# A change to a kernel

A Trainium2 kernel in raw Bass. Each change is traced through the code before it is run; then its result is given, and at the end why.

## The inputs

From the reference program:

~~~python
kernel_name = 'mk_metaformer_d1_conv_nchw384_r4_fc019b'
~~~

The reference program's inputs, by name, type and shape:

~~~text
x: float32 [1, 96, 48, 48]
L0_conv_w_qkv: float32 [288, 96]
L0_conv_b_qkv: float32 [288]
L0_conv_w_dw: float32 [288, 1, 3, 3]
L0_conv_b_dw: float32 [288]
L0_conv_w_proj: float32 [96, 96]
L0_conv_b_proj: float32 [96]
L0_conv_temperature: float32 [8, 1, 1]
L0_conv_a1: float32 [1]
L0_conv_a2: float32 [1]
L0_conv_a3: float32 [1]
L0_conv_a4: float32 [1]
L0_ffn_gate_w: float32 [96, 4]
L0_ffn_gate_b: float32 [4]
L0_ffn_w1: float32 [4, 96, 384]
L0_ffn_b1: float32 [4, 384]
L0_ffn_w2: float32 [4, 384, 96]
L0_ffn_b2: float32 [4, 96]
~~~

## The kernel

This version passes the check below. Parts that the changes do not touch are left out, as marked.

~~~python
import concourse.bass as bass
from concourse import mybir
from contextlib import ExitStack
F32 = mybir.dt.float32
F32R = mybir.dt.float32r
BF16 = mybir.dt.bfloat16
I32 = mybir.dt.int32
ALU = mybir.AluOpType
ACT = mybir.ActivationFunctionType
AX = mybir.AxisListType
C = 96
C1 = C + 1
IMG = 48
TOK = IMG * IMG
POOL = IMG // 2
PIX = POOL * POOL
PAD = POOL + 2
HEADS = 8
DH = C // HEADS
KEEP = (DH // 2, DH * 2 // 3, DH * 3 // 4, DH * 4 // 5)
CUTS = tuple(sorted(set(KEEP)))
NK = len(CUTS)
E = 4
HID = 4 * C
HT = HID // 128
NH = E * HT
BR = 5
BPX = BR * POOL
BLOCKS = (BPX,) * 4 + (PIX - 4 * BPX,)
NB = len(BLOCKS)
PH = 4
CH = PH * BPX
NT = NB * PH
NPAIR = NH // 2
LAG = 2
HB = 3
BANK = 512
HP = PIX // 2
TB = PIX // C
COLS = NB * CH
XW = C + E
P_QKV = 0
P_PROJ = P_QKV + 3 * C
P_PG = P_PROJ + C
P_PN = P_PG + E
P_GATE = P_PN + C1
P_DW = P_GATE + E
P_BDW = P_DW + 27
P_TEMP = P_BDW + 3
P_A = P_TEMP + 1
P_B2 = P_A + 4
P_END = P_B2 + E
K_ID = 0
K_BLK = K_ID + 128
K_THR = K_BLK + C
K_CEN = K_THR + DH * DH
K_GTHR = K_CEN + C
K_BG = K_GTHR + E * E
K_END = K_BG + E
S_RSQ = 0
S_NEG = S_RSQ + NT
S_EPS1 = S_NEG + NT
S_EPS2 = S_EPS1 + NT
S_GUARD = S_EPS2 + NT
S_END = S_GUARD + 1
LN1_GROUPS = (0, PH, 2 * PH, NT)
XT_PIECES = (0, 4, 8, 14, NT)
Q, K, V = 0, 1, 2
QKV_ORDER = ((Q, 0), (K, 0), (V, 0), (Q, 1), (K, 1), (V, 1), (Q, 2), (Q, 3), (K, 2), (Q, 4), (K, 3), (K, 4),
             (V, 2), (V, 3), (V, 4))
QKV_BANKS = (0, 1, 2, 6, 7)
QK_TURNS = {Q: (1, 2), K: (0, 5)}
XG_FIRST = 12
V_EARLY = 5
WHOLE = (0, 1, 2, 3)
KEPT = 4
R_MAGIC = 1596536000.0
R_C0 = 1.6056
R_K = 0.375 ** 0.5
IDLE_START = 18
def projected(g, c):
    return QKV_ORDER.index((g, c)) + 1
def owner(k):
    return ((0, 1, 2, 0) if k < 3 * PH else (1, 1, 2, 2))[k % PH]
def owner2(k):
    return (0, 1, 2, 0)[k % PH]
def owned(k, who, of):
    return sum(of(i) == who for i in range(k + 1))
def splits(n):
    return sum(i not in WHOLE for i in range(n + 1))
def finished(q):
    return tuple(e for e in range(E) if (HT * e + HT - 1) // 2 == q)
def build(nc, x, xt, par, b1, w1, w2, const, scratch, out):
    ctx = ExitStack()
    with ctx:
        def sb(name, shape, dt=F32):
            return ctx.enter_context(nc.sbuf_tensor(name, shape, dt))
        def sem(name):
            return ctx.enter_context(nc.semaphore(name))
        psum = ctx.enter_context(nc.psum_tensor("psum", [128, 8 * BANK], F32))
        def bank(b, rows=C, cols=BANK, at=0):
            return psum[0:rows, b * BANK + at:b * BANK + at + cols]
        xs = sb("xs", [C, COLS])
        pars = sb("pars", [C1, P_END])
        cst = sb("cst", [128, K_END])
        ident = cst[:, K_ID:K_ID + 128]
# ... lines 107 to 117 left out
        g1 = sb("g1", [C, E])
# ... lines 119 to 126 left out
        qkc = sb("qkc", [C, 2 * PIX])
        qkt = sb("qkt", [C, 2 * PIX])
        vc = sb("vc", [C, PIX])
        nbias = sb("nbias", [C, 1])
        warm = sb("warm", [C, 1])
        sqj = sb("sqj", [C, PIX])
        ssq = sb("ssq", [C, 3])
        rn = {n: sb("rn_" + n, [C, 2]) for n in ("v", "nv", "s", "t", "u", "y", "z", "w", "r")}
        rkc = sb("rkc", [C, 1])
        aw = sb("aw", [C, NK])
        rblk = sb("rblk", [C, C])
        sc_blk = sb("sc_blk", [C, C])
        sc = sb("sc", [C, DH])
        nmax = sb("nmax", [C, 1])
        ex = sb("ex", [C, DH])
        dif = sb("dif", [C, DH * DH])
# ... lines 143 to 152 left out
        gs = sb("gs", [BPX, NT * E])
        gm = sb("gm", [BPX, NT])
        gth = sb("gth", [BPX, NT * E])
# ... lines 156 to 162 left out
        gate_t = sb("gate_t", [NT * E, BPX])
        gb = sb("gb", [C, (NB - 1) * E * CH])
        hf = sb("hf", [128, HB * 2 * CH])
        h_hi = sb("h_hi", [128, HB * 2 * CH], F32R)
        h_lo = sb("h_lo", [128, HB * 2 * CH], F32R)
        y0 = pooled
        xt_in = [sem(f"xt_in{i}") for i in range(len(XT_PIECES) - 1)]
        x_in, par_in, ident_in, cst_in, w1_in, w2_in = (
            sem(n) for n in ("x_in", "par_in", "ident_in", "cst_in", "w1_in", "w2_in"))
# ... lines 172 to 174 left out
        g1_done, g1_copied, g2_done, g2_copied = (sem(n) for n in ("g1_done", "g1_copied", "g2_done", "g2_copied"))
# ... lines 176 to 179 left out
        turned, xn_ready = sem("turned"), sem("xn_ready")
        qkv_done, pool_done = sem("qkv_done"), sem("pool_done")
        vconv_done, v_half = sem("vconv_done"), sem("v_half")
        kconv_done, k_ready, q_first, q_tap, v_first, v_tap = (
            sem(n) for n in ("kconv_done", "k_ready", "q_first", "q_tap", "v_first", "v_tap"))
        aw_copied, aw_set = sem("aw_copied"), sem("aw_set")
        q_squared, k_squared, rk_done, spread_done = (
            sem(n) for n in ("q_squared", "k_squared", "rk_done", "spread_done"))
        qkt_done, qkt_copied, qt_copied, score_done = (
            sem(n) for n in ("qkt_done", "qkt_copied", "qt_copied", "score_done"))
        nmax_done, exp_done, att_ready, att_turned, att_copied = (
            sem(n) for n in ("nmax_done", "exp_done", "att_ready", "att_turned", "att_copied"))
        xg_done = sem("xg_done")
# ... lines 193 to 199 left out
        gs_done, tanh_done, gate_done, gate_turned, gate_copied, gate_out = (
            sem(n) for n in ("gs_done", "tanh_done", "gate_done", "gate_turned", "gate_copied", "gate_out"))
        gb_in = [sem(f"gb_in{c}") for c in range(NB)]
        l1_done, gelu_done, h_split, l2_done = (sem(n) for n in ("l1_done", "gelu_done", "h_split", "l2_done"))
        y0_done, kept_gated, y_gated = sem("y0_done"), sem("kept_gated"), sem("y_gated")
        acc = [sem(f"acc{c}") for c in range(NB)]
        out_done = sem("out_done")
        block = ctx.enter_context(nc.Block())
# ... lines 208 to 218 left out
        def half(ap, b, base=0):
            return ap[:, base + b * HP:base + (b + 1) * HP]
        def cols(ap, c, n=CH):
            return ap[:, c * n:(c + 1) * n]
        def phases(ap, c):
            return ap.rearrange("p (y n) -> p y n", y=PH)[:, :, 0:BLOCKS[c]]
        def block_of(ap, c):
            return phases(cols(ap, c), c)
        def out_of(b, c, rows=C):
            return phases(bank(b, rows, CH), c)
# ... lines 229 to 231 left out
        def pair_of(ap, n):
            return cols(ap, n % HB, 2 * CH).rearrange("p (j y n) -> p j y n", j=2, y=PH)[:, :, :, 0:BLOCKS[n // NPAIR]]
# ... lines 234 to 237 left out
        def turn_bank(c):
            return (3, 5)[c % 2]
# ... lines 240 to 248 left out
        def _(sp):
            for i, (a, b) in enumerate(zip(XT_PIECES, XT_PIECES[1:])):
                sp.dma_start(xte[:, a * C:b * C], xt[:, a * C:b * C]).then_inc(xt_in[i], 16)
            sp.dma_start(xs[:, :], x).then_inc(x_in, 16)
            sp.dma_start(w1s[0:C, :].rearrange("p (e h) -> p e h", e=E),
                         w1.rearrange("e d h -> d e h")).then_inc(w1_in, 16)
            sp.dma_start(w1s[C:C1, :], b1).then_inc(w1_in, 16)
            sp.dma_start(w2s[:, :].rearrange("p (j d) -> p j d", d=C),
                         w2.rearrange("e (t p) d -> p (e t) d", p=128)).then_inc(w2_in, 16)
            sp.wait_ge(gate_copied, 1)
            sp.dma_start(scratch, gate_t[:, :]).then_inc(gate_out, 16)
            sp.wait_ge(gate_out, 16)
            for c in range(NB):
                rows = scratch[c * PH * E:(c + 1) * PH * E, :].rearrange("a b -> (a b)")
                sp.dma_start(spread_gates(c), rows.unsqueeze(0).broadcast_to([C, E * CH])).then_inc(gb_in[c], 16)
            for c in range(NB):
                sp.wait_ge(acc[c], E + 1)
                sp.dma_start(out[:, c * CH:(c + 1) * CH], cols(xs, c)).then_inc(out_done, 16)
            sp.wait_ge(out_done, 16 * NB)
# ... lines 268 to 273 left out
            def normalise(k, src, done):
                pool.tensor_scalar(xnt[:, k * C:(k + 1) * C], src[:, k * C:(k + 1) * C], rs["r"][:, k:k + 1],
                                   rs["nmr"][:, k:k + 1], ALU.mult, ALU.add).then_inc(done[2], 1)
# ... lines 277 to 319 left out
        def _(act):
# ... lines 321 to 324 left out
            def normalise(k, src, done):
                act.activation(xnt[:, k * C:(k + 1) * C], src[:, k * C:(k + 1) * C], ACT.Identity,
                               scale=rs["r"][:, k:k + 1], bias=rs["nmr"][:, k:k + 1]).then_inc(done[1], 1)
            def take(c):
                act.wait_ge(turned, c + 1)
                act.activation(block_of(xn, c)[0:C], out_of(turn_bank(c), c), ACT.Copy).then_inc(xn_ready, 1)
# ... lines 331 to 333 left out
            act.wait_ge(ln1_rstd, 1)
            normalise(1, xte, normed)
            take(0)
            act.wait_ge(g1_done, 1)
            act.activation(g1[:, :], bank(4, cols=E, at=NT * E), ACT.Copy).then_inc(g1_copied, 1)
            act.wait_ge(ln1_rstd, 2)
            normalise(5, xte, normed)
            take(1)
            act.wait_ge(g2_done, 1)
            act.activation(pars[0:C1, P_PG:P_PG + E], bank(4, rows=C1, cols=E, at=NT * E), ACT.Copy).then_inc(
                g2_copied, 1)
            act.wait_ge(ln1_rstd, 3)
            normalise(9, xte, normed)
            normalise(12, xte, normed)
# ... lines 348 to 364 left out
            def turn_copy(g, b, at):
                act.wait_ge(qkt_done, at)
                act.activation(half(qkt, b, g * PIX), bank(QK_TURNS[g][b], cols=HP), ACT.Copy).then_inc(qkt_copied, 1)
# ... lines 368 to 388 left out
            act.wait_ge(k_squared, 1)
            act.activation(sqj[:, :], qkc[:, 0:PIX], ACT.Square, accum_out=ssq[:, 0:1]).then_inc(q_squared, 1)
            turn_copy(K, 0, 1)
            k_evict(1)
            act.wait_ge(q_squared, 1)
            k_square(1)
            turn_copy(Q, 1, 3)
            turn_copy(K, 1, 4)
            act.wait_ge(nmax_done, 1)
            act.activation(ex[:, :], sc[:, :], ACT.Exp, scale=rn["r"][:, 0:1], bias=nbias[:, 0:1]).then_inc(exp_done, 1)
            act.activation(warm[:, :], ssq[:, 0:1], ACT.Gelu)
            act.wait_ge(go_one, 1)
            def attended(b, i, j):
# ... lines 402 to 411 left out
            def take2(c):
                act.wait_ge(turned2, c + 1)
                act.activation(block_of(xn_hi, c)[0:C], out_of(turn_bank2(c), c), ACT.Copy).then_inc(xn2_hi, 1)
            def gelu(n):
                act.wait_ge(l1_done, n + 1)
                if n >= HB:
                    act.wait_ge(l2_done, 2 * (n - HB + 1))
                src = two_banks(n % 2 * 2, n // NPAIR)
                if n not in WHOLE:
                    act.activation(pair_of(h_hi, n), src, ACT.Gelu)
                act.activation(pair_of(hf, n), src, ACT.Gelu).then_inc(gelu_done, 1)
            def keep(e):
                act.wait_ge(l2_done, HT * (e + 1))
                act.activation(cols(y0, e), bank(4 + e % 2, cols=CH), ACT.Identity,
                               bias=pars[0:C, P_B2 + e:P_B2 + e + 1]).then_inc(y0_done, 1)
# ... lines 427 to 430 left out
            p_copy(1)
            gelu(0)
            gelu(1)
            act.wait_ge(ln2_rstd, 2)
            for k in range(PH, NT):
                if owner2(k) == 1:
                    normalise(k, x2t, normed2)
            gelu(2)
            take2(1)
            take2(2)
            act.wait_ge(gs_done, 1)
            act.activation(gth[:, :], gs[:, :], ACT.Tanh, scale=0.5).then_inc(tanh_done, 1)
            gelu(3)
            keep(0)
            gelu(4)
            keep(1)
            take2(3)
            act.wait_ge(gate_turned, 1)
            act.activation(gate_t[:, :], bank(7, NT * E, BPX), ACT.Copy).then_inc(gate_copied, 1)
            gelu(5)
            gelu(6)
            keep(2)
            take2(4)
            gelu(7)
            keep(3)
            for n in range(8, NB * NPAIR):
                gelu(n)
        @block.vector
        def _(dve):
            marks = [0]
            def mark(ins):
                marks[0] += 1
                ins.then_inc(dve_chain, 1)
                return marks[0]
            def need(n):
                dve.wait_ge(dve_chain, n)
            def rsqrt(b, z, rows, v, guard, op):
                at = {n: b[n][:, z] for n in b}
                n_cols = z.stop - z.start
                const = lambda of: steps[0:rows, of:of + n_cols]
# ... lines 471 to 491 left out
                n = mark(dve.scalar_tensor_tensor(at["w"], at["z"], 10 * R_K / 3, at["z"], ALU.add, ALU.mult))
                yield
                need(n)
                n = mark(dve.scalar_tensor_tensor(at["r"], at["w"], 5 * R_K * R_K, at["s"], ALU.add, ALU.mult))
                yield
                need(n)
            def moments(z, which):
                return mv[:, :].rearrange("p (t k) -> p t k", k=2)[:, z, which]
            def less_mean(z, done):
# ... lines 501 to 509 left out
            def normalise(k, src, done):
                dve.tensor_scalar(xnt[:, k * C:(k + 1) * C], src[:, k * C:(k + 1) * C], mv[:, 2 * k:2 * k + 1],
                                  rs["r"][:, k:k + 1], ALU.subtract, ALU.mult).then_inc(done[0], 1)
# ... lines 513 to 582 left out
                dve.scalar_tensor_tensor(o, tap(V, t, 1), w, o, ALU.mult, ALU.add).then_inc(v_tap, 1)
            for t in range(1, V_EARLY + 1):
                v_add_tap(t)
            dve.wait_ge(qkt_done, 2)
            dve.tensor_copy(half(qkt, 0), bank(QK_TURNS[Q][0], cols=HP)).then_inc(qt_copied, 1)
            dve.wait_ge(k_squared, 2)
            need(mark(dve.tensor_tensor(ssq[:, 1:2], ssq[:, 1:2], ssq[:, 2:3], ALU.add)))
            for _ in rsqrt(rn, slice(1, 2), C, ssq[:, 1:2], S_GUARD, ALU.max):
                pass
            dve.tensor_copy(rkc[:, :], rn["r"][:, 1:2]).then_inc(rk_done, 1)
            blk = cst[0:C, K_BLK:K_BLK + C]
            dve.wait_ge(cst_in, 16)
            dve.wait_ge(q_squared, 1)
            q_norm = rsqrt(rn, slice(0, 1), C, ssq[:, 0:1], S_GUARD, ALU.max)
            next(q_norm)
            dve.wait_ge(spread_done, 1)
            n = mark(dve.scalar_tensor_tensor(rblk[:, :], bank(6, cols=C), pars[0:C, P_TEMP:P_TEMP + 1], blk, ALU.mult,
                                              ALU.mult))
            next(q_norm)
            need(n)
            dve.wait_ge(score_done, 1)
            n = mark(dve.tensor_tensor(sc_blk[:, :], bank(3, cols=C), rblk[:, :], ALU.mult))
            next(q_norm)
            need(n)
            n = mark(dve.tensor_reduce(sc[:, :], sc_blk[:, :].rearrange("p (h d) -> p d h", d=DH), AX.X, ALU.add))
            next(q_norm)
            need(n)
            n_max = mark(dve.tensor_reduce(nmax[:, :], sc[:, :], AX.X, ALU.max, negate=True))
            sq3 = lambda t: t.rearrange("p (i j) -> p i j", j=DH)
            other = sc[:, :].unsqueeze(1).broadcast_to([C, DH, DH])
            own = sc[:, :].unsqueeze(2).broadcast_to([C, DH, DH])
            n = mark(dve.tensor_tensor(sq3(dif[:, :]), other, own, ALU.subtract))
            next(q_norm)
            next(q_norm)
            need(n)
            n = mark(dve.tensor_tensor(dif[:, :], dif[:, :], cst[0:C, K_THR:K_THR + DH * DH], ALU.is_gt))
            for _ in q_norm:
                pass
            need(n_max)
            dve.tensor_tensor(nbias[:, :], nmax[:, :], rn["r"][:, 0:1], ALU.mult).then_inc(nmax_done, 1)
            need(n)
            need(mark(dve.tensor_reduce(rank[:, :], sq3(dif[:, :]), AX.X, ALU.add)))
            dve.wait_ge(exp_done, 1)
            for i, cut in enumerate(CUTS):
# ... lines 627 to 643 left out
            def add_x(c):
                dve.wait_ge(x2p_done, 1 if c == 0 else 2)
                p = bank(7, BPX, C, at=c * XW).unsqueeze(1).broadcast_to([BPX, PH, C])
                dve.tensor_tensor(cols(x2t, c, PH * C).rearrange("p (y n) -> p y n", y=PH), p,
                                  cols(xte, c, PH * C).rearrange("p (y n) -> p y n", y=PH),
                                  ALU.add).then_inc(x2t_added, 1)
            def stats2(k):
                dve.wait_ge(x2t_added, k // PH + 1)
                dve.bn_stats(stats[:, k * 6:(k + 1) * 6], x2t[:, k * C:(k + 1) * C]).then_inc(ln2_stats, 1)
# ... lines 653 to 655 left out
            def low2(c):
                dve.wait_ge(xn2_hi, c + 1)
                dve.tensor_tensor(block_of(xn_lo, c)[0:C], out_of(turn_bank2(c), c),
                                  block_of(xn_hi, c)[0:C].bitcast(F32), ALU.subtract).then_inc(xn2_lo, 1)
# ... lines 660 to 672 left out
            stats2(4)
            stats2(5)
            low2(0)
            stats2(6)
            stats2(7)
            add_x(2)
            for k in range(8, 12):
                stats2(k)
            xg = bank(4, BPX, NT * E).rearrange("p (c y e) -> p c y e", c=NB, y=PH)
            pg = bank(7, BPX, NB * XW).rearrange("p (c n) -> p c n", c=NB)[:, :, C:XW].unsqueeze(2).broadcast_to(
                [BPX, NB, PH, E])
            dve.wait_ge(xg_done, 1)
            gs4 = gs[:, :].rearrange("p (c y e) -> p c y e", c=NB, y=PH)
            gs_sum = mark(dve.tensor_copy(gs4, xg))
            add_x(3)
            add_x(4)
            need(gs_sum)
            dve.tensor_tensor(gs4, pg, gs4, ALU.add).then_inc(gs_read, 1)
            for k in range(12, NT):
                stats2(k)
            for k in range(PH, NT):
                n = moments2(k)
# ... lines 695 to 715 left out
            n = mark(dve.tensor_tensor(by_pair, by_pair, thr, ALU.is_gt))
            need(n)
            n = mark(dve.tensor_reduce(grank[:, :], g4, AX.X, ALU.add))
            low2(1)
            low2(2)
            dve.wait_ge(tanh_done, 1)
            n = mark(dve.tensor_scalar(gden[:, :], gth[:, :], -1.0, 1.0, ALU.mult, ALU.add))
            mark(dve.tensor_scalar(gnum[:, :], gth[:, :], 1.0, None, ALU.add))
# ... lines 724 to 732 left out
            def add_residual(c):
                p = pr[:, c * BPX:c * BPX + BLOCKS[c]].unsqueeze(1).broadcast_to([C, PH, BLOCKS[c]])
                dve.tensor_tensor(block_of(xs, c), block_of(xs, c), p, ALU.add).then_inc(acc[c], 1)
            def split(n):
                if n in WHOLE:
                    return
                dve.wait_ge(gelu_done, n + 1)
                dve.tensor_tensor(pair_of(h_lo, n), pair_of(hf, n), pair_of(h_hi, n).bitcast(F32),
                                  ALU.subtract).then_inc(h_split, 1)
            def weigh(c, e):
                dve.wait_ge(gb_in[c], 16)
                g = c * E + e
                if g < KEPT:
# ... lines 746 to 757 left out
                    dve.wait_ge(y_gated, g - KEPT + 1)
                dve.wait_ge(acc[c], e + 1)
                dve.tensor_tensor(block_of(xs, c), block_of(xs, c), phases(slot(g), c), ALU.add).then_inc(acc[c], 1)
            dve.wait_ge(x_in, 16)
            dve.wait_ge(xg_done, 1)
            dve.wait_ge(proj_copied, 2)
            split(4)
            low2(3)
            add_residual(0)
            split(5)
            for c in range(1, NB):
                add_residual(c)
            last = NB * NPAIR - 1
            for n in range(NPAIR, last + 1):
                c, p = divmod(n, NPAIR)
                split(n)
                if n == 6:
                    low2(4)
                d, q = divmod(n - LAG, NPAIR)
                for e in finished(q) if d else ():
                    weigh(d, e)
# ... lines 779 to 789 left out
        def _(pe):
            def idle(n, b):
                for _ in range(n):
                    pe.matmul(bank(b, 128), idle_b[:, 0:128], idle_b[:, :], start=True, stop=True)
# ... lines 794 to 799 left out
            def turn(c):
                if c >= 2:
                    pe.wait_ge(xn_ready, c - 1)
                n = BLOCKS[c]
                for y in range(PH):
                    k = c * PH + y
                    pe.wait_ge(normed[owner(k)], owned(k, owner(k), owner))
                    ins = pe.transpose(bank(turn_bank(c), cols=n, at=y * BPX), xnt[0:n, k * C:(k + 1) * C],
                                       ident[0:n, 0:n])
                ins.then_inc(turned, 1)
            def x_scores(a, b):
                for k in range(a, b):
                    ins = pe.matmul(bank(4, BPX, E, at=k * E), xs[:, k * BPX:(k + 1) * BPX], g1[:, :], start=True,
                                    stop=True)
                return ins
# ... lines 815 to 826 left out
            def v_convolve(t):
                if t == 0:
                    pe.wait_ge(pool_done, projected(V, NB - 1))
                pe.wait_ge(diag_set, 9 + t + 1)
                ins = pe.matmul(bank(7, cols=HP), diag[:, (9 + t) * C:(10 + t) * C], tap(V, t, 0), start=(t == 0),
                                stop=(t == 8))
                if t == 8:
                    ins.then_inc(vconv_done, 1)
            def project_qkv(n):
                g, c = QKV_ORDER[n]
                pe.wait_ge(xn_ready, c + 1)
                if n >= 5:
                    pe.wait_ge(pool_done, n - 4)
                pe.matmul(out_of(QKV_BANKS[n % 5], c), pars[0:C1, P_QKV + g * C:P_QKV + (g + 1) * C], block_of(xn, c),
                          start=True, stop=True).then_inc(qkv_done, 1)
            pe.wait_ge(idle_set, 1)
            idle(IDLE_START, 3)
            pe.wait_ge(ident_in, 16)
            turn(0)
            idle(2, 0)
            pe.wait_ge(cst_in, 16)
            pe.wait_ge(par_in, 32)
            pe.matmul(bank(4, cols=E, at=NT * E), cst[0:C, K_CEN:K_CEN + C], pars[0:C, P_GATE:P_GATE + E], start=True,
                      stop=True).then_inc(g1_done, 1)
            pe.wait_ge(xn_left, 1)
            pe.wait_ge(xn_right, 1)
            for n in range(3):
                project_qkv(n)
            turn(1)
            pe.wait_ge(g1_copied, 1)
            pe.matmul(bank(4, rows=C1, cols=E, at=NT * E), pars[0:C, P_PN:P_PN + C1], g1[:, :], start=True,
                      stop=True).then_inc(g2_done, 1)
            for n in range(3, 6):
                project_qkv(n)
            pe.wait_ge(g2_copied, 1)
            pe.wait_ge(x_in, 16)
            x_scores(0, XG_FIRST)
            pe.wait_ge(xn_ready, 2)
            idle(2, 3)
            turn(2)
            idle(2, 5)
            turn(3)
            project_qkv(6)
            turn(4)
# ... lines 871 to 874 left out
            def turn_pixels(g, b):
                for t in range(TB // 2):
                    at = g * PIX + b * HP + t * C
                    ins = pe.transpose(bank(QK_TURNS[g][b], cols=C, at=t * C), qkc[:, at:at + C], ident[0:C, 0:C])
                ins.then_inc(qkt_done, 1)
            def scores(j):
                return pe.matmul(bank(3, cols=C), qkt[:, j * C:(j + 1) * C], qkt[:, PIX + j * C:PIX + (j + 1) * C],
                                 start=(j == 0), stop=(j == TB - 1))
# ... lines 883 to 886 left out
            pe.wait_ge(pool_done, projected(V, 2))
            turn_pixels(Q, 0)
            turn_pixels(Q, 1)
            pe.wait_ge(k_ready, 2)
            turn_pixels(K, 1)
            pe.wait_ge(qt_copied, 1)
            pe.wait_ge(qkt_copied, 1)
            for j in range(TB // 2):
                scores(j)
            pe.wait_ge(qkt_copied, 3)
            for j in range(TB // 2, TB):
                ins = scores(j)
            ins.then_inc(score_done, 1)
            v_convolve(0)
            pe.wait_ge(rk_done, 1)
            pe.wait_ge(pool_done, projected(V, 3))
            pe.matmul(bank(6, cols=C), rkc[:, :].broadcast_to([C, C]), ident[0:C, 0:C], start=True,
                      stop=True).then_inc(spread_done, 1)
            for t in range(1, 9):
                v_convolve(t)
            pe.wait_ge(att_ready, 1)
            pe.transpose(bank(3, cols=C, at=128), att_blk[:, :], ident[0:C, 0:C]).then_inc(att_turned, 1)
            idle(2, 2)
            pe.wait_ge(v_half, 1)
            pe.wait_ge(att_copied, 1)
            pe.matmul(bank(0, cols=HP), att_t[:, :], half(vc, 0), start=True, stop=True).then_inc(av_done, 1)
            idle(2, 2)
            def project(c):
                return pe.matmul(bank(7, BPX, XW, at=c * XW), go[:, c * BPX:(c + 1) * BPX], pars[:, P_PROJ:P_PROJ + XW],
                                 start=True, stop=True)
            def turn2(c):
                if c == 1:
                    pe.wait_ge(proj_copied, 2)
                if c == 2:
                    pe.wait_ge(gs_read, 1)
                if c >= 3:
                    pe.wait_ge(xn2_lo, c - 1)
                if c == 4:
                    pe.wait_ge(gate_copied, 1)
                n = BLOCKS[c]
                for y in range(PH):
                    k = c * PH + y
                    pe.wait_ge(normed2[owner2(k)], owned(k, owner2(k), owner2))
                    ins = pe.transpose(bank(turn_bank2(c), cols=n, at=y * BPX), xnt[0:n, k * C:(k + 1) * C],
                                       ident[0:n, 0:n])
                ins.then_inc(turned2, 1)
            pe.wait_ge(go_done, 1)
            project(0).then_inc(x2p_done, 1)
            x_scores(XG_FIRST, NT).then_inc(xg_done, 1)
            pe.wait_ge(v_tap, 8)
            pe.matmul(bank(1, cols=HP), att_t[:, :], half(vc, 1), start=True, stop=True).then_inc(av_done, 1)
            idle(3, 2)
            pe.wait_ge(go_done, 3)
            pe.wait_ge(att_copied, 1)
            pe.wait_ge(spread_done, 1)
# ... lines 942 to 945 left out
            for c in range(1, NB):
                ins = project(c)
            ins.then_inc(x2p_done, 1)
            idle(5, 2)
            turn2(0)
            idle(3, 2)
            def first(n):
                c, p = divmod(n, NPAIR)
                if n == 1:
                    pe.wait_ge(proj_copied, 1)
                if n >= 2:
                    pe.wait_ge(gelu_done, n - 1)
                if p == 0:
                    pe.wait_ge(xn2_hi, c + 1)
                for j in (2 * p, 2 * p + 1):
                    w = slice(j * 128, (j + 1) * 128)
                    ins = three(out_of(2 * (n % 2) + j % 2, c, 128), w1_hi[:, w], w1_lo[:, w], block_of(xn_hi, c),
                                block_of(xn_lo, c), low=(xn2_lo, c + 1) if j == 0 else None)
                ins.then_inc(l1_done, 1)
            def output_free(g):
                if g == 0:
                    pe.wait_ge(gs_read, 1)
                if g < 2:
                    return
                if g - 2 < KEPT:
                    pe.wait_ge(y0_done, g - 1)
                else:
                    pe.wait_ge(y_gated, g - 2 - KEPT + 1)
            def second(n):
                c, p = divmod(n, NPAIR)
                if n in WHOLE:
                    pe.wait_ge(gelu_done, n + 1)
                else:
                    pe.wait_ge(w_lo, 2 * E)
                    pe.wait_ge(h_split, splits(n))
                for j in (2 * p, 2 * p + 1):
                    e, t = divmod(j, HT)
                    if t == 0:
                        output_free(c * E + e)
                    o = out_of(4 + e % 2, c)
                    w = slice(j * C, (j + 1) * C)
                    if n in WHOLE:
                        ins = pe.matmul(o, w2s[:, w], pair_of(hf, n)[:, j % 2], start=(t == 0), stop=(t == HT - 1))
                    else:
                        ins = three(o, w2_hi[:, w], w2_lo[:, w], pair_of(h_hi, n)[:, j % 2], pair_of(h_lo, n)[:, j % 2],
                                    start=(t == 0), stop=(t == HT - 1))
                    ins.then_inc(l2_done, 1)
            pe.wait_ge(w_lo, E)
            pe.wait_ge(w2_in, 16)
            pe.wait_ge(hl_rows, 2)
            for n in range(NB * NPAIR):
                first(n)
                if n == 3:
                    turn2(1)
                    turn2(2)
                if n == 4:
                    turn2(3)
                if n == 5:
                    pe.wait_ge(gate_done, 1)
                    pe.wait_ge(xn2_lo, 3)
                    pe.transpose(bank(7, NT * E, BPX), gate[:, :], ident[0:BPX, 0:BPX]).then_inc(gate_turned, 1)
                if n == 6:
                    turn2(4)
                if n >= LAG:
                    second(n - LAG)
            for n in range(NB * NPAIR - LAG, NB * NPAIR):
                second(n)
def _constants(gate_b):
# ... lines 1014 to 1022 left out
def kernel(x, L0_conv_w_qkv, L0_conv_b_qkv, L0_conv_w_dw, L0_conv_b_dw, L0_conv_w_proj, L0_conv_b_proj,
# ... lines 1024 to 1058 left out
    args = [nc.dram_tensor(n, a.shape, mb.dt.float32, kind="ExternalInput").ap() for n, a in arrays.items()]
    scratch = nc.dram_tensor("gates", (NT * E, BPX), mb.dt.float32, kind="Internal").ap()
    out = nc.dram_tensor("out", (C, COLS), mb.dt.float32, kind="ExternalOutput").ap()
# ... lines 1062 to 1067 left out
~~~

## The check

Each version is built for the chip and then run in the instruction-level simulator with its race detector on. The run must end, and the outputs must be finite and agree with the reference within bounds. A version can fail by a data race, a semaphore race, a deadlock, NaN or inf, wrong values, a read of memory that it has not written, or a refusal by the build. The simulator fills memory that was never written with NaN and refuses most reads of bytes that still belong to an earlier tile.

## Change 1, to the kernel above

~~~diff
--- before.py
+++ after.py
@@ -62,28 +62,28 @@
 S_EPS1 = S_NEG + NT
 S_EPS2 = S_EPS1 + NT
 S_GUARD = S_EPS2 + NT
-S_END = S_GUARD + 1
+S_END = S_GUARD + 2
 LN1_GROUPS = (0, PH, 2 * PH, NT)
 XT_PIECES = (0, 4, 8, 14, NT)
 Q, K, V = 0, 1, 2
 QKV_ORDER = ((Q, 0), (K, 0), (V, 0), (Q, 1), (K, 1), (V, 1), (Q, 2), (Q, 3), (K, 2), (Q, 4), (K, 3), (K, 4),
              (V, 2), (V, 3), (V, 4))
 QKV_BANKS = (0, 1, 2, 6, 7)
-QK_TURNS = {Q: (1, 2), K: (0, 5)}
-XG_FIRST = 12
+QK_TURNS = {Q: (1, 2), K: (0, 0)}
+XG_CUTS = (0, 12, 15, 17, NT)
 V_EARLY = 5
 WHOLE = (0, 1, 2, 3)
 KEPT = 4
 R_MAGIC = 1596536000.0
 R_C0 = 1.6056
 R_K = 0.375 ** 0.5
-IDLE_START = 18
+IDLE_START = 16
 def projected(g, c):
     return QKV_ORDER.index((g, c)) + 1
 def owner(k):
     return ((0, 1, 2, 0) if k < 3 * PH else (1, 1, 2, 2))[k % PH]
 def owner2(k):
-    return (0, 1, 2, 0)[k % PH]
+    return ((0, 1, 2, 0) if k < 2 * PH else (1, 2, 1, 2) if k < 3 * PH else (0, 1, 2, 2))[k % PH]
 def owned(k, who, of):
     return sum(of(i) == who for i in range(k + 1))
 def splits(n):
@@ -127,12 +127,11 @@
         qkc = sb("qkc", [C, 2 * PIX])
         qkt = sb("qkt", [C, 2 * PIX])
         vc = sb("vc", [C, PIX])
-        nbias = sb("nbias", [C, 1])
+        rqt = sb("rqt", [C, 1])
         warm = sb("warm", [C, 1])
         sqj = sb("sqj", [C, PIX])
         ssq = sb("ssq", [C, 3])
         rn = {n: sb("rn_" + n, [C, 2]) for n in ("v", "nv", "s", "t", "u", "y", "z", "w", "r")}
-        rkc = sb("rkc", [C, 1])
         aw = sb("aw", [C, NK])
         rblk = sb("rblk", [C, C])
         sc_blk = sb("sc_blk", [C, C])
@@ -180,13 +179,12 @@
         turned, xn_ready = sem("turned"), sem("xn_ready")
         qkv_done, pool_done = sem("qkv_done"), sem("pool_done")
         vconv_done, v_half = sem("vconv_done"), sem("v_half")
-        kconv_done, k_ready, q_first, q_tap, v_first, v_tap = (
-            sem(n) for n in ("kconv_done", "k_ready", "q_first", "q_tap", "v_first", "v_tap"))
+        kconv_done, k_ready, k_late, q_first, q_tap, v_first, v_tap = (
+            sem(n) for n in ("kconv_done", "k_ready", "k_late", "q_first", "q_tap", "v_first", "v_tap"))
         aw_copied, aw_set = sem("aw_copied"), sem("aw_set")
         q_squared, k_squared, rk_done, spread_done = (
             sem(n) for n in ("q_squared", "k_squared", "rk_done", "spread_done"))
-        qkt_done, qkt_copied, qt_copied, score_done = (
-            sem(n) for n in ("qkt_done", "qkt_copied", "qt_copied", "score_done"))
+        qkt_done, qkt_copied, score_done = sem("qkt_done"), sem("qkt_copied"), sem("score_done")
         nmax_done, exp_done, att_ready, att_turned, att_copied = (
             sem(n) for n in ("nmax_done", "exp_done", "att_ready", "att_turned", "att_copied"))
         xg_done = sem("xg_done")
@@ -201,6 +199,7 @@
             sem(n) for n in ("gs_done", "tanh_done", "gate_done", "gate_turned", "gate_copied", "gate_out"))
         gb_in = [sem(f"gb_in{c}") for c in range(NB)]
         l1_done, gelu_done, h_split, l2_done = (sem(n) for n in ("l1_done", "gelu_done", "h_split", "l2_done"))
+        last_l1, last_gelu, last_split = sem("last_l1"), sem("last_gelu"), sem("last_split")
         y0_done, kept_gated, y_gated = sem("y0_done"), sem("kept_gated"), sem("y_gated")
         acc = [sem(f"acc{c}") for c in range(NB)]
         out_done = sem("out_done")
@@ -249,6 +248,7 @@
         def _(sp):
             for i, (a, b) in enumerate(zip(XT_PIECES, XT_PIECES[1:])):
                 sp.dma_start(xte[:, a * C:b * C], xt[:, a * C:b * C]).then_inc(xt_in[i], 16)
+            sp.wait_ge(xt_in[1], 16)
             sp.dma_start(xs[:, :], x).then_inc(x_in, 16)
             sp.dma_start(w1s[0:C, :].rearrange("p (e h) -> p e h", e=E),
                          w1.rearrange("e d h -> d e h")).then_inc(w1_in, 16)
@@ -334,14 +334,13 @@
             act.wait_ge(ln1_rstd, 1)
             normalise(1, xte, normed)
             take(0)
-            act.wait_ge(g1_done, 1)
-            act.activation(g1[:, :], bank(4, cols=E, at=NT * E), ACT.Copy).then_inc(g1_copied, 1)
             act.wait_ge(ln1_rstd, 2)
             normalise(5, xte, normed)
             take(1)
+            act.wait_ge(g1_done, 1)
+            act.activation(g1[:, :], bank(4, cols=E, at=NT * E), ACT.Copy).then_inc(g1_copied, 1)
             act.wait_ge(g2_done, 1)
-            act.activation(pars[0:C1, P_PG:P_PG + E], bank(4, rows=C1, cols=E, at=NT * E), ACT.Copy).then_inc(
-                g2_copied, 1)
+            act.activation(pars[0:C1, P_PG:P_PG + E], bank(5, rows=C1, cols=E), ACT.Copy).then_inc(g2_copied, 1)
             act.wait_ge(ln1_rstd, 3)
             normalise(9, xte, normed)
             normalise(12, xte, normed)
@@ -389,13 +388,15 @@
             act.wait_ge(k_squared, 1)
             act.activation(sqj[:, :], qkc[:, 0:PIX], ACT.Square, accum_out=ssq[:, 0:1]).then_inc(q_squared, 1)
             turn_copy(K, 0, 1)
-            k_evict(1)
             act.wait_ge(q_squared, 1)
-            k_square(1)
+            act.wait_ge(kconv_done, 2)
+            act.activation(half(sqj, 1), bank(5, cols=HP), ACT.Square, bias=conv_bias(K),
+                           accum_out=ssq[:, 2:3]).then_inc(k_squared, 1)
+            turn_copy(Q, 0, 2)
             turn_copy(Q, 1, 3)
             turn_copy(K, 1, 4)
             act.wait_ge(nmax_done, 1)
-            act.activation(ex[:, :], sc[:, :], ACT.Exp, scale=rn["r"][:, 0:1], bias=nbias[:, 0:1]).then_inc(exp_done, 1)
+            act.activation(ex[:, :], sc[:, :], ACT.Exp, bias=nmax[:, 0:1]).then_inc(exp_done, 1)
             act.activation(warm[:, :], ssq[:, 0:1], ACT.Gelu)
             act.wait_ge(go_one, 1)
             def attended(b, i, j):
@@ -420,6 +421,13 @@
                 if n not in WHOLE:
                     act.activation(pair_of(h_hi, n), src, ACT.Gelu)
                 act.activation(pair_of(hf, n), src, ACT.Gelu).then_inc(gelu_done, 1)
+            def last_gelus(n):
+                act.wait_ge(l2_done, 2 * (n - HB + 1))
+                for j in range(2):
+                    act.wait_ge(last_l1, j + 1)
+                    src = two_banks(n % 2 * 2, n // NPAIR)[:, j]
+                    act.activation(pair_of(h_hi, n)[:, j], src, ACT.Gelu)
+                    act.activation(pair_of(hf, n)[:, j], src, ACT.Gelu).then_inc(last_gelu, 1)
             def keep(e):
                 act.wait_ge(l2_done, HT * (e + 1))
                 act.activation(cols(y0, e), bank(4 + e % 2, cols=CH), ACT.Identity,
@@ -431,30 +439,35 @@
             p_copy(1)
             gelu(0)
             gelu(1)
+            gelu(2)
             act.wait_ge(ln2_rstd, 2)
             for k in range(PH, NT):
                 if owner2(k) == 1:
                     normalise(k, x2t, normed2)
-            gelu(2)
+            gelu(3)
+            keep(0)
+            act.wait_ge(gs_done, 1)
+            act.activation(gth[:, :], gs[:, :], ACT.Tanh, scale=0.5).then_inc(tanh_done, 1)
+            gelu(4)
+            keep(1)
             take2(1)
             take2(2)
-            act.wait_ge(gs_done, 1)
-            act.activation(gth[:, :], gs[:, :], ACT.Tanh, scale=0.5).then_inc(tanh_done, 1)
-            gelu(3)
-            keep(0)
-            gelu(4)
-            keep(1)
-            take2(3)
-            act.wait_ge(gate_turned, 1)
-            act.activation(gate_t[:, :], bank(7, NT * E, BPX), ACT.Copy).then_inc(gate_copied, 1)
             gelu(5)
             gelu(6)
             keep(2)
-            take2(4)
             gelu(7)
             keep(3)
-            for n in range(8, NB * NPAIR):
+            act.wait_ge(gate_turned, 1)
+            act.activation(gate_t[:, :], bank(7, NT * E, BPX), ACT.Copy).then_inc(gate_copied, 1)
+            gelu(8)
+            gelu(9)
+            take2(3)
+            gelu(10)
+            gelu(11)
+            take2(4)
+            for n in range(12, NB * NPAIR - 1):
                 gelu(n)
+            last_gelus(NB * NPAIR - 1)
         @block.vector
         def _(dve):
             marks = [0]
@@ -464,7 +477,7 @@
                 return marks[0]
             def need(n):
                 dve.wait_ge(dve_chain, n)
-            def rsqrt(b, z, rows, v, guard, op):
+            def rsqrt(b, z, rows, v, guard, op, done=None):
                 at = {n: b[n][:, z] for n in b}
                 n_cols = z.stop - z.start
                 const = lambda of: steps[0:rows, of:of + n_cols]
@@ -492,9 +505,15 @@
                 n = mark(dve.scalar_tensor_tensor(at["w"], at["z"], 10 * R_K / 3, at["z"], ALU.add, ALU.mult))
                 yield
                 need(n)
-                n = mark(dve.scalar_tensor_tensor(at["r"], at["w"], 5 * R_K * R_K, at["s"], ALU.add, ALU.mult))
-                yield
-                need(n)
+                last = dve.scalar_tensor_tensor(at["r"], at["w"], 5 * R_K * R_K, at["s"], ALU.add, ALU.mult)
+                if done:
+                    last.then_inc(done, 1)
+                    yield
+                    dve.wait_ge(done, 1)
+                else:
+                    n = mark(last)
+                    yield
+                    need(n)
             def moments(z, which):
                 return mv[:, :].rearrange("p (t k) -> p t k", k=2)[:, z, which]
             def less_mean(z, done):
@@ -583,44 +602,28 @@
                 dve.scalar_tensor_tensor(o, tap(V, t, 1), w, o, ALU.mult, ALU.add).then_inc(v_tap, 1)
             for t in range(1, V_EARLY + 1):
                 v_add_tap(t)
-            dve.wait_ge(qkt_done, 2)
-            dve.tensor_copy(half(qkt, 0), bank(QK_TURNS[Q][0], cols=HP)).then_inc(qt_copied, 1)
             dve.wait_ge(k_squared, 2)
+            dve.tensor_scalar(half(qkc, 1, PIX), bank(5, cols=HP), pars[0:C, P_BDW + K:P_BDW + K + 1], None,
+                              ALU.add).then_inc(k_late, 1)
             need(mark(dve.tensor_tensor(ssq[:, 1:2], ssq[:, 1:2], ssq[:, 2:3], ALU.add)))
-            for _ in rsqrt(rn, slice(1, 2), C, ssq[:, 1:2], S_GUARD, ALU.max):
+            dve.wait_ge(q_squared, 1)
+            for _ in rsqrt(rn, slice(0, 2), C, ssq[:, 0:2], S_GUARD, ALU.max, rk_done):
                 pass
-            dve.tensor_copy(rkc[:, :], rn["r"][:, 1:2]).then_inc(rk_done, 1)
+            n = mark(dve.tensor_tensor(rqt[:, :], rn["r"][:, 0:1], pars[0:C, P_TEMP:P_TEMP + 1], ALU.mult))
             blk = cst[0:C, K_BLK:K_BLK + C]
             dve.wait_ge(cst_in, 16)
-            dve.wait_ge(q_squared, 1)
-            q_norm = rsqrt(rn, slice(0, 1), C, ssq[:, 0:1], S_GUARD, ALU.max)
-            next(q_norm)
+            need(n)
             dve.wait_ge(spread_done, 1)
-            n = mark(dve.scalar_tensor_tensor(rblk[:, :], bank(6, cols=C), pars[0:C, P_TEMP:P_TEMP + 1], blk, ALU.mult,
-                                              ALU.mult))
-            next(q_norm)
-            need(n)
+            need(mark(dve.scalar_tensor_tensor(rblk[:, :], bank(6, cols=C), rqt[:, 0:1], blk, ALU.mult, ALU.mult)))
             dve.wait_ge(score_done, 1)
-            n = mark(dve.tensor_tensor(sc_blk[:, :], bank(3, cols=C), rblk[:, :], ALU.mult))
-            next(q_norm)
-            need(n)
-            n = mark(dve.tensor_reduce(sc[:, :], sc_blk[:, :].rearrange("p (h d) -> p d h", d=DH), AX.X, ALU.add))
-            next(q_norm)
-            need(n)
-            n_max = mark(dve.tensor_reduce(nmax[:, :], sc[:, :], AX.X, ALU.max, negate=True))
+            need(mark(dve.tensor_tensor(sc_blk[:, :], bank(3, cols=C), rblk[:, :], ALU.mult)))
+            need(mark(dve.tensor_reduce(sc[:, :], sc_blk[:, :].rearrange("p (h d) -> p d h", d=DH), AX.X, ALU.add)))
+            dve.tensor_reduce(nmax[:, :], sc[:, :], AX.X, ALU.max, negate=True).then_inc(nmax_done, 1)
             sq3 = lambda t: t.rearrange("p (i j) -> p i j", j=DH)
             other = sc[:, :].unsqueeze(1).broadcast_to([C, DH, DH])
             own = sc[:, :].unsqueeze(2).broadcast_to([C, DH, DH])
-            n = mark(dve.tensor_tensor(sq3(dif[:, :]), other, own, ALU.subtract))
-            next(q_norm)
-            next(q_norm)
-            need(n)
-            n = mark(dve.tensor_tensor(dif[:, :], dif[:, :], cst[0:C, K_THR:K_THR + DH * DH], ALU.is_gt))
-            for _ in q_norm:
-                pass
-            need(n_max)
-            dve.tensor_tensor(nbias[:, :], nmax[:, :], rn["r"][:, 0:1], ALU.mult).then_inc(nmax_done, 1)
-            need(n)
+            need(mark(dve.tensor_tensor(sq3(dif[:, :]), other, own, ALU.subtract)))
+            need(mark(dve.tensor_tensor(dif[:, :], dif[:, :], cst[0:C, K_THR:K_THR + DH * DH], ALU.is_gt)))
             need(mark(dve.tensor_reduce(rank[:, :], sq3(dif[:, :]), AX.X, ALU.add)))
             dve.wait_ge(exp_done, 1)
             for i, cut in enumerate(CUTS):
@@ -673,22 +676,18 @@
             stats2(4)
             stats2(5)
             low2(0)
-            stats2(6)
-            stats2(7)
-            add_x(2)
-            for k in range(8, 12):
-                stats2(k)
             xg = bank(4, BPX, NT * E).rearrange("p (c y e) -> p c y e", c=NB, y=PH)
             pg = bank(7, BPX, NB * XW).rearrange("p (c n) -> p c n", c=NB)[:, :, C:XW].unsqueeze(2).broadcast_to(
                 [BPX, NB, PH, E])
             dve.wait_ge(xg_done, 1)
             gs4 = gs[:, :].rearrange("p (c y e) -> p c y e", c=NB, y=PH)
             gs_sum = mark(dve.tensor_copy(gs4, xg))
+            add_x(2)
             add_x(3)
             add_x(4)
             need(gs_sum)
             dve.tensor_tensor(gs4, pg, gs4, ALU.add).then_inc(gs_read, 1)
-            for k in range(12, NT):
+            for k in range(6, NT):
                 stats2(k)
             for k in range(PH, NT):
                 n = moments2(k)
@@ -716,8 +715,6 @@
             n = mark(dve.tensor_tensor(by_pair, by_pair, thr, ALU.is_gt))
             need(n)
             n = mark(dve.tensor_reduce(grank[:, :], g4, AX.X, ALU.add))
-            low2(1)
-            low2(2)
             dve.wait_ge(tanh_done, 1)
             n = mark(dve.tensor_scalar(gden[:, :], gth[:, :], -1.0, 1.0, ALU.mult, ALU.add))
             mark(dve.tensor_scalar(gnum[:, :], gth[:, :], 1.0, None, ALU.add))
@@ -739,6 +736,11 @@
                 dve.wait_ge(gelu_done, n + 1)
                 dve.tensor_tensor(pair_of(h_lo, n), pair_of(hf, n), pair_of(h_hi, n).bitcast(F32),
                                   ALU.subtract).then_inc(h_split, 1)
+            def last_splits(n):
+                for j in range(2):
+                    dve.wait_ge(last_gelu, j + 1)
+                    dve.tensor_tensor(pair_of(h_lo, n)[:, j], pair_of(hf, n)[:, j],
+                                      pair_of(h_hi, n)[:, j].bitcast(F32), ALU.subtract).then_inc(last_split, 1)
             def weigh(c, e):
                 dve.wait_ge(gb_in[c], 16)
                 g = c * E + e
@@ -758,20 +760,30 @@
                     dve.wait_ge(y_gated, g - KEPT + 1)
                 dve.wait_ge(acc[c], e + 1)
                 dve.tensor_tensor(block_of(xs, c), block_of(xs, c), phases(slot(g), c), ALU.add).then_inc(acc[c], 1)
+            split(4)
+            low2(1)
+            split(5)
+            low2(2)
             dve.wait_ge(x_in, 16)
             dve.wait_ge(xg_done, 1)
             dve.wait_ge(proj_copied, 2)
-            split(4)
-            low2(3)
-            add_residual(0)
-            split(5)
-            for c in range(1, NB):
+            for c in range(2):
                 add_residual(c)
             last = NB * NPAIR - 1
             for n in range(NPAIR, last + 1):
                 c, p = divmod(n, NPAIR)
-                split(n)
+                if n == last:
+                    last_splits(n)
+                else:
+                    split(n)
                 if n == 6:
+                    add_residual(2)
+                    add_residual(3)
+                if n == 7:
+                    add_residual(4)
+                if n == 9:
+                    low2(3)
+                if n == 11:
                     low2(4)
                 d, q = divmod(n - LAG, NPAIR)
                 for e in finished(q) if d else ():
@@ -807,8 +819,8 @@
                     ins = pe.transpose(bank(turn_bank(c), cols=n, at=y * BPX), xnt[0:n, k * C:(k + 1) * C],
                                        ident[0:n, 0:n])
                 ins.then_inc(turned, 1)
-            def x_scores(a, b):
-                for k in range(a, b):
+            def x_scores(i):
+                for k in range(XG_CUTS[i], XG_CUTS[i + 1]):
                     ins = pe.matmul(bank(4, BPX, E, at=k * E), xs[:, k * BPX:(k + 1) * BPX], g1[:, :], start=True,
                                     stop=True)
                 return ins
@@ -844,27 +856,26 @@
             pe.wait_ge(ident_in, 16)
             turn(0)
             idle(2, 0)
-            pe.wait_ge(cst_in, 16)
             pe.wait_ge(par_in, 32)
-            pe.matmul(bank(4, cols=E, at=NT * E), cst[0:C, K_CEN:K_CEN + C], pars[0:C, P_GATE:P_GATE + E], start=True,
-                      stop=True).then_inc(g1_done, 1)
             pe.wait_ge(xn_left, 1)
             pe.wait_ge(xn_right, 1)
             for n in range(3):
                 project_qkv(n)
             turn(1)
-            pe.wait_ge(g1_copied, 1)
-            pe.matmul(bank(4, rows=C1, cols=E, at=NT * E), pars[0:C, P_PN:P_PN + C1], g1[:, :], start=True,
-                      stop=True).then_inc(g2_done, 1)
+            pe.wait_ge(cst_in, 16)
+            pe.matmul(bank(4, cols=E, at=NT * E), cst[0:C, K_CEN:K_CEN + C], pars[0:C, P_GATE:P_GATE + E], start=True,
+                      stop=True).then_inc(g1_done, 1)
             for n in range(3, 6):
                 project_qkv(n)
-            pe.wait_ge(g2_copied, 1)
+            pe.wait_ge(g1_copied, 1)
+            pe.matmul(bank(5, rows=C1, cols=E), pars[0:C, P_PN:P_PN + C1], g1[:, :], start=True,
+                      stop=True).then_inc(g2_done, 1)
+            idle(2, 3)
             pe.wait_ge(x_in, 16)
-            x_scores(0, XG_FIRST)
-            pe.wait_ge(xn_ready, 2)
+            x_scores(0)
             idle(2, 3)
             turn(2)
-            idle(2, 5)
+            pe.wait_ge(g2_copied, 1)
             turn(3)
             project_qkv(6)
             turn(4)
@@ -887,30 +898,29 @@
             pe.wait_ge(pool_done, projected(V, 2))
             turn_pixels(Q, 0)
             turn_pixels(Q, 1)
-            pe.wait_ge(k_ready, 2)
+            pe.wait_ge(k_late, 1)
+            pe.wait_ge(qkt_copied, 1)
             turn_pixels(K, 1)
-            pe.wait_ge(qt_copied, 1)
-            pe.wait_ge(qkt_copied, 1)
+            pe.wait_ge(qkt_copied, 2)
             for j in range(TB // 2):
                 scores(j)
-            pe.wait_ge(qkt_copied, 3)
+            pe.wait_ge(qkt_copied, 4)
             for j in range(TB // 2, TB):
                 ins = scores(j)
             ins.then_inc(score_done, 1)
-            v_convolve(0)
             pe.wait_ge(rk_done, 1)
             pe.wait_ge(pool_done, projected(V, 3))
-            pe.matmul(bank(6, cols=C), rkc[:, :].broadcast_to([C, C]), ident[0:C, 0:C], start=True,
+            pe.matmul(bank(6, cols=C), rn["r"][:, 1:2].broadcast_to([C, C]), ident[0:C, 0:C], start=True,
                       stop=True).then_inc(spread_done, 1)
-            for t in range(1, 9):
+            for t in range(9):
                 v_convolve(t)
             pe.wait_ge(att_ready, 1)
             pe.transpose(bank(3, cols=C, at=128), att_blk[:, :], ident[0:C, 0:C]).then_inc(att_turned, 1)
-            idle(2, 2)
+            x_scores(1)
             pe.wait_ge(v_half, 1)
             pe.wait_ge(att_copied, 1)
             pe.matmul(bank(0, cols=HP), att_t[:, :], half(vc, 0), start=True, stop=True).then_inc(av_done, 1)
-            idle(2, 2)
+            x_scores(2)
             def project(c):
                 return pe.matmul(bank(7, BPX, XW, at=c * XW), go[:, c * BPX:(c + 1) * BPX], pars[:, P_PROJ:P_PROJ + XW],
                                  start=True, stop=True)
@@ -932,10 +942,10 @@
                 ins.then_inc(turned2, 1)
             pe.wait_ge(go_done, 1)
             project(0).then_inc(x2p_done, 1)
-            x_scores(XG_FIRST, NT).then_inc(xg_done, 1)
             pe.wait_ge(v_tap, 8)
             pe.matmul(bank(1, cols=HP), att_t[:, :], half(vc, 1), start=True, stop=True).then_inc(av_done, 1)
-            idle(3, 2)
+            x_scores(3).then_inc(xg_done, 1)
+            idle(2, 2)
             pe.wait_ge(go_done, 3)
             pe.wait_ge(att_copied, 1)
             pe.wait_ge(spread_done, 1)
@@ -946,7 +956,7 @@
             for c in range(1, NB):
                 ins = project(c)
             ins.then_inc(x2p_done, 1)
-            idle(5, 2)
+            idle(2, 2)
             turn2(0)
             idle(3, 2)
             def first(n):
@@ -961,7 +971,10 @@
                     w = slice(j * 128, (j + 1) * 128)
                     ins = three(out_of(2 * (n % 2) + j % 2, c, 128), w1_hi[:, w], w1_lo[:, w], block_of(xn_hi, c),
                                 block_of(xn_lo, c), low=(xn2_lo, c + 1) if j == 0 else None)
-                ins.then_inc(l1_done, 1)
+                    if n == NB * NPAIR - 1:
+                        ins.then_inc(last_l1, 1)
+                if n < NB * NPAIR - 1:
+                    ins.then_inc(l1_done, 1)
             def output_free(g):
                 if g == 0:
                     pe.wait_ge(gs_read, 1)
@@ -975,11 +988,13 @@
                 c, p = divmod(n, NPAIR)
                 if n in WHOLE:
                     pe.wait_ge(gelu_done, n + 1)
-                else:
+                elif n < NB * NPAIR - 1:
                     pe.wait_ge(w_lo, 2 * E)
                     pe.wait_ge(h_split, splits(n))
                 for j in (2 * p, 2 * p + 1):
                     e, t = divmod(j, HT)
+                    if n == NB * NPAIR - 1:
+                        pe.wait_ge(last_split, j - 2 * p + 1)
                     if t == 0:
                         output_free(c * E + e)
                     o = out_of(4 + e % 2, c)
@@ -995,19 +1010,19 @@
             pe.wait_ge(hl_rows, 2)
             for n in range(NB * NPAIR):
                 first(n)
-                if n == 3:
+                if n >= LAG:
+                    second(n - LAG)
+                if n == 4:
                     turn2(1)
                     turn2(2)
-                if n == 4:
-                    turn2(3)
-                if n == 5:
+                if n == 7:
                     pe.wait_ge(gate_done, 1)
                     pe.wait_ge(xn2_lo, 3)
                     pe.transpose(bank(7, NT * E, BPX), gate[:, :], ident[0:BPX, 0:BPX]).then_inc(gate_turned, 1)
-                if n == 6:
+                if n == 9:
+                    turn2(3)
+                if n == 11:
                     turn2(4)
-                if n >= LAG:
-                    second(n - LAG)
             for n in range(NB * NPAIR - LAG, NB * NPAIR):
                 second(n)
 def _constants(gate_b):
~~~

### Trace

1. Hunks in order.
 - Constants: `S_END` +1, `QK_TURNS[K]` = (0, 0), `XG_CUTS`, `IDLE_START`, `owner2`.
 - Buffers: `rqt` replaces `nbias`; `rkc` goes.
 - Semaphores: `k_late`, `last_l1`, `last_gelu`, `last_split` in, `qt_copied` out.
 - SP: x load waits for `xt_in[1]`.
 - ACT: g1/g2 copies after `take(1)`, g2 read from bank 5; K square from bank 5; copy of (Q,0); exp bias `nmax`; `last_gelus`; gelu, keep, take2 and gate copy reordered.
 - DVE: `rsqrt(done)`, K eviction, two-column norm, score scaling, gs/add_x/stats order, low2/residual order, `last_splits`.
 - PE: g1/g2 placement, `x_scores` in four pieces, K turn in bank 0, `rn["r"]` spread, last pair split, turn2 and gate transpose later.

2. Sizes: BLOCKS = (120,120,120,120,96), CH = 480, NT = 20, HT = 3, NPAIR = 6, 30 pairs. HP = 288, TB = 6.

3. Does g2 in bank 5 overwrite `turn(1)` before `take(1)` reads it? `turn_bank(1)` is 5. PE issues `project_qkv(3)`, which is (Q,1), and it does `wait_ge(xn_ready, 2)`; only then comes g2. `take(1)` raised that count, so bank 5 is free. `turn(3)` writes bank 5 after `wait_ge(g2_copied, 1)`. The `idle(2, 3)` calls follow `xn_ready` 1 from `project_qkv(0)`.

4. Can the early section lock? ACT reaches g1 after `take(1)`, which needs `turned` 2; PE has issued `turn(1)`. PE then runs projections 3 to 5, and `project_qkv(5)` waits `pool_done` 1 before g2. If ACT issued that eviction after its g2 wait, this would lock. `pool_block` and its caller are left out, so the issuing engine is not printed; the source is PSUM, so GpSimd is excluded. This stays as residual risk. The SP wait needs only a DMA already issued, so x arrives later.

5. K second half. `kconv_done` 2, then ACT squares `bank(5)` with bias and `accum_out=ssq[:, 2:3]`, raising `k_squared` to 2. DVE waits `k_squared` 2 before reading the same bank and raising `k_late`, so the two readers do not meet. That both should use bank 5 rests on left-out `k_convolve`; the old turn of (K,1) into bank 5 only after `k_ready` 2 is consistent. `sqj` half 1 follows the Q square through `wait_ge(q_squared, 1)`. `conv_bias` is defined in left-out lines.

6. Turn counts. `qkt_done`: K0 = 1, Q0 = 2, Q1 = 3, K1 = 4. ACT copies K0, Q0, Q1, K1, raising `qkt_copied` to 1, 2, 3, 4. K1 reuses bank 0 after `qkt_copied` 1. Scores 0..2 need K0 and Q0: wait 2. Scores 3..5 wait 4. The av matmuls later in banks 0 and 1 follow that wait. No cycle: K1 waits for DVE `k_late`, DVE waits for ACT `k_squared` 2, and ACT's square precedes every wait on a later turn.

7. `rsqrt` with z = slice(0, 2). `steps[0:rows, S_GUARD:S_GUARD+2]` is read; the buffer now has the second column. Is it filled? The fill is left out, so a slice ending at `S_END` cannot be confirmed. `ssq[:, 0:1]` is covered by `q_squared`, column 1 by `need`. The last step raises `rk_done` once and DVE waits on it before `rqt`. PE reads `rn["r"][:, 1:2]` after the same wait.

8. Arithmetic. The spread gives bank 6 [m, n] = rk[n]. `rblk` = rk[n]·(rq[m]·temp)·blk, so `sc` is fully normalised; `nmax` is minus its maximum, and `Exp` of sc + nmax equals the former scaled form. Ranks compare differences scaled by a positive factor. The threshold lies in `_constants`; a sizeable nonzero threshold would matter, which is unseen.

9. Bank 6 for the spread: (V,3) is index 13, 13 % 5 = 3, bank 6, and `pool_done` 14 is waited. Moving `v_convolve(0)` later affects bank 7 only, and `pool_done` 15 is still waited.

10. `x_scores`: pieces 0..11, 12..14, 15..16, 17..19 cover NT once, columns 0..79 of bank 4. g1 sits at 80..83 and was copied before (`g1_copied`). `xg_done` rises after the last piece, DVE copies after it, and expert 0 writes bank 4 only after `gs_read`. `add_x(2..4)` precede the final gs add, so bank 7 readers are issued before the op that raises `gs_read`; ScalarE/VectorE queues are strict FIFO and, by the Trainium skill's VectorE page, a following op starts after the pipe empties.

11. Stage loop, pairs 0..5. PE n = 2: first(2), second(0) (`gs_read`). ACT gelu(2), normalises, gelu(3) needs `l2_done` 2. keep(0) needs 3: second(1), at n = 3. gelu(4) needs 4. keep(1) needs 6: second(2), at n = 4. Then turn2(1), turn2(2) feed take2(1), take2(2). second(3) at n = 5 opens expert 2: `y0_done` 1 is there.

12. Middle. PE first(6) needs `gelu_done` 5, `xn2_hi` 2, `xn2_lo` 2; DVE supplies split(4), low2(1). second(4) needs `h_split` 1. At n = 7 second(5) needs split(5), then the gate transpose needs low2(2), `xn2_lo` 3. ACT keep(3) needs `l2_done` 12, satisfied by second(5). Gate copy follows. first(8) needs `gelu_done` 7; second(6) needs `y0_done` 3, given before gelu(7).

13. n = 9: first(9), second(7) (`y0_done` 4), turn2(3). ACT gelu(9) needs `l2_done` 14, then take2(3). DVE split(9), low2(3), then weigh(1,0), whose `gb_in` depends on the earlier gate copy. second(9) at n = 11 needs `y_gated` 1: available. gelu(11) needs `l2_done` 18: second(8). turn2(4), take2(4), low2(4) follow without a back edge. first(18) and first(24) use them much later.

14. Does delayed turn2 read `xnt` after reuse? `slot` and `spread_gates` are left out. Old turn2(4) already followed `gate_copied`, so the gate spread did not need its end; slot aliasing cannot be traced.

15. `owner2`: blocks 0 and 1 unchanged; block 2 is (1,2,1,2), blocks 3 and 4 (0,1,2,2). `owned` recomputes every count. ACT's printed loop filters by `owner2(k) == 1`; the other loops are left out.

16. Residuals: all five are issued by n = 7, after `xg_done`, and weigh(2, ·) starts past n = 14.

17. Last pair 29: first(29) waits `gelu_done` 28, freeing banks 2 and 3. `last_l1` rises after j = 10 (bank 2), then j = 11 (bank 3), so ACT reads one bank while PE writes another. `last_gelus` waits `l2_done` 54 = pairs 0..26, freeing slot 2. `last_split` 1 and 2 gate j = 10 and 11. `gelu(28)` needs `l1_done` 29, the exact total; `splits(28)` = 25 matches split(4..28).

18. Weighing: no printed line yields a cycle, a shared-bank access or a stale count. The riskiest new access is the DVE read of bank 5 beside ACT's square, closed by `dve.wait_ge(k_squared, 2)`. Remaining doubt lies in the guard column's fill, the owner of `pool_done`, and unseen aliases. A pass is expected.

Verdict before the run: it passes the check (chance of passing: 83 in 100).

### Result

The version passed the check. It also gave the right result on a Trainium2 chip.

## Why change 1 passed

A near version failed with a data race:

~~~text
PsumBankConflict: PSUM bank conflict (core 0): Activation READ(psum) and the earlier DVE READ(psum) both use PSUM bank 5, partitions 0-31, and nothing orders them: the earlier instruction is DVE instruction #115 and engine Activation is only synchronized with DVE instructions through #109.
[cut]
~~~

From that version to this one:

~~~diff
--- before.py
+++ after.py
@@ -185,6 +185,5 @@
         q_squared, k_squared, rk_done, spread_done = (
             sem(n) for n in ("q_squared", "k_squared", "rk_done", "spread_done"))
-        qkt_done, qkt_copied, qt_copied, score_done = (
-            sem(n) for n in ("qkt_done", "qkt_copied", "qt_copied", "score_done"))
+        qkt_done, qkt_copied, score_done = sem("qkt_done"), sem("qkt_copied"), sem("score_done")
         nmax_done, exp_done, att_ready, att_turned, att_copied = (
             sem(n) for n in ("nmax_done", "exp_done", "att_ready", "att_turned", "att_copied"))
@@ -394,4 +393,5 @@
             act.activation(half(sqj, 1), bank(5, cols=HP), ACT.Square, bias=conv_bias(K),
                            accum_out=ssq[:, 2:3]).then_inc(k_squared, 1)
+            turn_copy(Q, 0, 2)
             turn_copy(Q, 1, 3)
             turn_copy(K, 1, 4)
@@ -603,10 +603,7 @@
             for t in range(1, V_EARLY + 1):
                 v_add_tap(t)
-            dve.wait_ge(kconv_done, 2)
+            dve.wait_ge(k_squared, 2)
             dve.tensor_scalar(half(qkc, 1, PIX), bank(5, cols=HP), pars[0:C, P_BDW + K:P_BDW + K + 1], None,
                               ALU.add).then_inc(k_late, 1)
-            dve.wait_ge(qkt_done, 2)
-            dve.tensor_copy(half(qkt, 0), bank(QK_TURNS[Q][0], cols=HP)).then_inc(qt_copied, 1)
-            dve.wait_ge(k_squared, 2)
             need(mark(dve.tensor_tensor(ssq[:, 1:2], ssq[:, 1:2], ssq[:, 2:3], ALU.add)))
             dve.wait_ge(q_squared, 1)
@@ -905,8 +902,8 @@
             pe.wait_ge(qkt_copied, 1)
             turn_pixels(K, 1)
-            pe.wait_ge(qt_copied, 1)
+            pe.wait_ge(qkt_copied, 2)
             for j in range(TB // 2):
                 scores(j)
-            pe.wait_ge(qkt_copied, 3)
+            pe.wait_ge(qkt_copied, 4)
             for j in range(TB // 2, TB):
                 ins = scores(j)
~~~

The easiest place to break is PSUM bank 5, which now has two readers for the second half of K. ScalarE squares it with `act.activation(half(sqj, 1), bank(5, cols=HP), ACT.Square, ...)`, and VectorE evicts it with `dve.tensor_scalar(half(qkc, 1, PIX), bank(5, cols=HP), ...)`. The Trainium skill's PSUM page says two engines on one bank and quadrant collide even when both only read.

Here the order comes from `dve.wait_ge(k_squared, 2)`: the second increment is attached to the Square itself, so the eviction starts after it completes. The near version had `dve.wait_ge(kconv_done, 2)` there, the same condition the Square waits for, and waited on `k_squared` only after the eviction. Both readers were then released together. Its message reports just that: an Activation read and a DVE read of bank 5, partitions 0-31, unordered. Instruction #115 is likely the eviction and the Activation read likely the Square; the message prints no operands.

The same edit gives the copy of (Q, 0) to ScalarE. The counts follow: `qkt_copied` 2 covers K0 and Q0 before the first scores, and 4 covers all halves. `k_late` still holds `turn_pixels(K, 1)` until `qkc` is written. The near version on a chip is not run; this version ran correctly on one.

The trace in hindsight. The forecast was right. Step 5 decided it, and step 18 names the very access and wait that separate the two versions. One false statement, in step 10: "a following op starts after the pipe empties". The VectorE page adds that a next op which is not held starts earlier, so that sentence is no general ordering; nothing in the run turned on it. Recounted and correct: `qkt_copied` 1 to 4, `l2_done` 54 for pairs 0 to 26, `splits(28)` = 25, `pool_done` 14 for (V, 3). Steps 4, 5, 7, 8, 14 and 15 leaned on left-out lines: the issuer of `pool_done`, `k_convolve`, the second guard column, the threshold, the `slot` aliases and other normalise loops. The pass shows none of them broke the tested run.

To carry over. When an eviction from PSUM is moved to another engine while a second engine still reads that bank, check that one reader waits on the other's completion; a shared wait on the producing matmul does not order two reads.
